# DLRM tower: embedding gathers, pairwise dot products and a three-layer MLP

A Trainium2 kernel in raw Bass, and a series of changes to it. Each change is traced through the code, then its result is given.

The kernel works on tiles of 128 samples; the first tile and the last are written out and a `Fori` loop covers those between, with the later layers of each tile run one tile behind. Pool gathers 27 embedding rows per sample into `emb`, PE transposes them in 7 groups through the two banks of `ps_t`, and ACT and DVE split each fp32 value into an fp32r high part and a remainder. PE multiplies these parts by the split weights into `ps_acc`, forms the pairwise dot products from `emb_t`, and runs the second layer. In the first tile SP streams the weights through 6 stage slots that lie in `emb_t[:, 1]`, and ACT and DVE split them into `w_hi` and `w_lo`. Each engine runs its own instruction stream, and semaphores alone order one engine against another and against the DMAs.

## The inputs

The reference program's inputs, by name, type and shape:

~~~text
dense_ctx: float32 [2048, 16]
ids: int32 [2048, 27]
tbl_0: float32 [1000, 128]
tbl_1: float32 [12500, 128]
tbl_2: float32 [1250, 128]
tbl_3: float32 [125000, 128]
tbl_4: float32 [12500, 128]
tbl_5: float32 [1000, 128]
tbl_6: float32 [1000, 128]
tbl_7: float32 [12500, 128]
tbl_8: float32 [1250, 128]
tbl_9: float32 [12500, 128]
tbl_10: float32 [1250, 128]
tbl_11: float32 [12500, 128]
tbl_12: float32 [12500, 128]
tbl_13: float32 [12500, 128]
tbl_14: float32 [1250, 128]
tbl_15: float32 [1000, 128]
tbl_16: float32 [12500, 128]
tbl_17: float32 [12500, 128]
tbl_18: float32 [1000, 128]
tbl_19: float32 [1000, 128]
tbl_20: float32 [1000, 128]
tbl_21: float32 [1000, 128]
tbl_22: float32 [1000, 128]
tbl_23: float32 [1000, 128]
tbl_24: float32 [1000, 128]
tbl_25: float32 [1000, 128]
tbl_26: float32 [1000, 128]
W_top1: float32 [3823, 512]
b_top1: float32 [512]
W_top2: float32 [512, 256]
b_top2: float32 [256]
W_top3: float32 [256, 1]
~~~

## The kernel

This version passes the check below.

~~~python
import concourse.bass as bass
from concourse import mybir
from contextlib import ExitStack
def dlrm_tower_kernel(nc, dense_ctx, ids, tables, w_top1, b_top1, w_top2, b_top2, w_top3, out):
    fp32 = mybir.dt.float32
    fp32r = mybir.dt.float32r
    i32 = mybir.dt.int32
    ALU = mybir.AluOpType
    ACT = mybir.ActivationFunctionType
    P = 128
    BATCH, NF = ids.shape
    D = tables[0].shape[1]
    NCTX = dense_ctx.shape[1]
    K1, H1 = w_top1.shape
    H2 = w_top2.shape[1]
    TILES = BATCH // P
    NPAIR = NF * (NF - 1) // 2
    NCOL = NPAIR + NCTX
    assert D == P and K1 == NF * D + NCOL and TILES % 2 == 0 and H1 == 512
    GF = 4
    GROUPS = [list(range(f, min(f + GF, NF))) for f in range(0, NF, GF)]
    NG = len(GROUPS)
    assert NG % 2 == 1
    COL_CHUNKS = [(c, min(P, NCOL - c)) for c in range(0, NCOL, P)]
    FULL = NCOL // P
    W1_CHUNKS = NF + len(COL_CHUNKS)
    K2 = H1 // P
    PER = H1 // H2
    W_CHUNKS = W1_CHUNKS + K2 // PER
    STAGES = 6
    Q = 32
    R = NF - 1
    HALF = Q // 2
    ctx = ExitStack()
    with ctx:
        def sb(name, shape, dt=fp32):
            return ctx.enter_context(nc.sbuf_tensor(name, shape, dt))
        def ps(name, shape):
            return ctx.enter_context(nc.psum_tensor(name, shape, fp32))
        def sem(name):
            return ctx.enter_context(nc.semaphore(name))
        w_hi = sb("w_hi", [P, W_CHUNKS, H1], fp32r)
        w_lo = sb("w_lo", [P, W_CHUNKS, H1], fp32r)
        emb = sb("emb", [P, NF * D])
        emb_t = sb("emb_t", [P, 2, NF * P])
        emb_hi = sb("emb_hi", [P, 2, GF * P], fp32r)
        emb_lo = sb("emb_lo", [P, 2, GF * P], fp32r)
        idx = sb("idx", [P, 2, NF], i32)
        ident = sb("ident", [P, P])
        gram = sb("gram", [P, R, Q])
        cols = sb("cols", [P, 2, NCOL])
        cols_hi = sb("cols_hi", [P, len(COL_CHUNKS) * P], fp32r)
        cols_lo = sb("cols_lo", [P, len(COL_CHUNKS) * P], fp32r)
        h1 = sb("h1", [P, H1])
        h1_hi = sb("h1_hi", [P, H1], fp32r)
        h1_lo = sb("h1_lo", [P, H1], fp32r)
        h2 = sb("h2", [P, H2])
        h2_w = sb("h2_w", [P, H2])
        y = sb("y", [P, 2])
        b1_rows = sb("b1_rows", [P, H1])
        b2_rows = sb("b2_rows", [P, H2])
        w3_rows = sb("w3_rows", [P, H2])
        stage = emb_t[:, 1, 0:STAGES * H1].rearrange("p (s n) -> p s n", s=STAGES)
        ps_t = ps("ps_t", [P, 2, GF * P])
        ps_acc = ps("ps_acc", [P, 2, H1])
        ps_gram = ps("ps_gram", [P, 2, 512])
        ps_late = ps("ps_late", [P, 512])
        ps_h2 = ps("ps_h2", [P, 512])
        s_ids = [sem(f"s_ids{p}") for p in range(2)]
        s_ctx = [sem(f"s_ctx{p}") for p in range(2)]
        s_const = sem("s_const")
        s_w_raw = [sem(f"s_w_raw{s}") for s in range(STAGES)]
        s_gather = [sem(f"s_gather{g}") for g in range(NG)]
        s_started = sem("s_started")
        s_zero = sem("s_zero")
        s_ident = sem("s_ident")
        s_gram_clear = sem("s_gram_clear")
        s_w_hi = sem("s_w_hi")
        s_w_lo = sem("s_w_lo")
        s_emb_t = sem("s_emb_t")
        s_emb_x = sem("s_emb_x")
        s_emb_lo = sem("s_emb_lo")
        s_emb_mm = sem("s_emb_mm")
        s_gram = sem("s_gram")
        s_gram_out = sem("s_gram_out")
        s_cols = sem("s_cols")
        s_cols_t = sem("s_cols_t")
        s_cols_hi = sem("s_cols_hi")
        s_cols_lo = sem("s_cols_lo")
        s_acc = sem("s_acc")
        s_h1 = sem("s_h1")
        s_h1_t = sem("s_h1_t")
        s_h1_hi = sem("s_h1_hi")
        s_h1_lo = sem("s_h1_lo")
        s_l2 = sem("s_l2")
        s_h2 = sem("s_h2")
        s_y = sem("s_y")
        s_stored = [sem(f"s_stored{p}") for p in range(2)]
        LAST = (TILES - 1, TILES // 2 - 1, 1)
        def over_tiles(eng, tile):
            tile((0, 0, 0), None)
            with eng.Fori(0, TILES // 2 - 1) as i:
                tile((2 * i + 1, i, 1), (2 * i, i, 0))
                tile((2 * i + 2, i + 1, 0), (2 * i + 1, i, 1))
            tile(LAST, (LAST[0] - 1, LAST[1], 0))
        def is_first(t):
            return isinstance(t, int) and t == 0
        block = ctx.enter_context(nc.Block())
        @block.sync
        def _(sp):
            def load_ids(t, p):
                sp.dma_start(idx[:, p, :], ids[bass.ds(t * P, P), :]).then_inc(s_ids[p], 16)
            def load_ctx(t, p):
                sp.dma_start(cols[:, p, NPAIR:NCOL],
                             dense_ctx[bass.ds(t * P, P), :]).then_inc(s_ctx[p], 16)
            def load_weights(c):
                if c >= STAGES:
                    sp.wait_ge(s_w_lo, c - STAGES + 1)
                s = c % STAGES
                if c < W1_CHUNKS:
                    rows = min(P, K1 - c * P)
                    sp.dma_start(stage[0:rows, s, :],
                                 w_top1[c * P:c * P + rows, :]).then_inc(s_w_raw[s], 16)
                else:
                    k = (c - W1_CHUNKS) * PER
                    sp.dma_start(stage[:, s, :].rearrange("p (k n) -> p k n", k=PER),
                                 w_top2[k * P:(k + PER) * P, :].rearrange("(k p) n -> p k n", p=P)
                                 ).then_inc(s_w_raw[s], 16)
            def store(t, p):
                sp.wait_ge(s_y, t + 1)
                sp.dma_start(out[bass.ds(t * P, P), :], y[:, p:p + 1]).then_inc(s_stored[p], 16)
            load_ids(0, 0)
            load_weights(0)
            load_ids(1, 1)
            for c in range(1, W_CHUNKS):
                load_weights(c)
            def tile(t, p):
                sp.wait_ge(s_emb_t, NG * t)
                load_ids(t + 1, 1 - p)
                sp.wait_ge(s_cols_t, t)
                load_ctx(t + 1, 1 - p)
                store(t - 1, 1 - p)
            with sp.Fori(0, TILES // 2 - 1) as i:
                tile(2 * i + 1, 1)
                tile(2 * i + 2, 0)
            store(TILES - 2, 0)
            store(TILES - 1, 1)
            for p in range(2):
                sp.wait_ge(s_stored[p], 16 * (TILES // 2))
        @block.gpsimd
        def _(pool):
            pool.memset(ident[:, :], 0.0).then_inc(s_zero, 1)
            pool.wait_ge(s_zero, 1)
            pool.affine_select(out=ident[:, :], in_=ident[:, :], compare_op=ALU.not_equal, fill=1.0,
                               base=0, pattern=[[-1, P]], channel_multiplier=1).then_inc(s_ident, 1)
            def tile(now, before):
                t, u, p = now
                pool.wait_ge(s_ids[p], 16 * u + 16)
                for g, group in enumerate(GROUPS):
                    if not is_first(t):
                        pool.wait_ge(s_emb_t, NG * t - NG + g + 1)
                    pool.sem_inc(s_started, 1)
                    for f in group:
                        pool.indirect_dma_start(
                            out=emb[:, f * D:(f + 1) * D], out_offset=None, in_=tables[f],
                            in_offset=bass.IndirectOffsetOnAxis(ap=idx[:, p, f:f + 1], axis=0)
                        ).then_inc(s_gather[g], 16)
            over_tiles(pool, tile)
        @block.tensor
        def _(pe):
            def transpose_group(t, p, g):
                slot = (p + g) % 2
                group = GROUPS[g]
                pe.wait_ge(s_gather[g], (t + 1) * (16 * len(group)))
                if not (is_first(t) and g < 2):
                    pe.wait_ge(s_emb_lo, NG * t + g - 1)
                for n, f in enumerate(group):
                    last = pe.transpose(ps_t[:, slot, n * P:(n + 1) * P],
                                        emb[:, f * D:(f + 1) * D], ident[:, :])
                last.then_inc(s_emb_t, 1)
            def split_product(acc, x_hi, x_lo, c, lo, hi, start, stop):
                rows = x_hi.shape[0]
                pe.matmul(acc, x_hi, w_hi[0:rows, c, lo:hi], start=start, stop=False)
                pe.matmul(acc, x_hi, w_lo[0:rows, c, lo:hi], start=False, stop=False)
                return pe.matmul(acc, x_lo, w_hi[0:rows, c, lo:hi], start=False, stop=stop)
            def multiply_group(t, p, g):
                slot = (p + g) % 2
                if g == 0 and not is_first(t):
                    pe.wait_ge(s_h1, t - 1)
                pe.wait_ge(s_emb_lo, NG * t + g + 1)
                if is_first(t):
                    pe.wait_ge(s_w_lo, GROUPS[g][-1] + 1)
                for n, f in enumerate(GROUPS[g]):
                    last = split_product(ps_acc[:, p, :], emb_hi[:, slot, n * P:(n + 1) * P],
                                         emb_lo[:, slot, n * P:(n + 1) * P], f, 0, H1,
                                         start=(f == 0), stop=False)
                last.then_inc(s_emb_mm, 1)
            def gram_matrices(t, p):
                pe.wait_ge(s_emb_x, NG * t + NG)
                if is_first(t):
                    pe.wait_ge(s_gram_clear, 1)
                else:
                    pe.wait_ge(s_gram_out, t)
                for q in range(Q):
                    for j in range(P // Q):
                        sample = emb_t[:, p, j * Q + q:NF * P:P]
                        last = pe.matmul(
                            ps_gram[j * Q:j * Q + R, q // HALF, (q % HALF) * R:(q % HALF + 1) * R],
                            sample[:, 0:R], sample[:, 1:NF], start=True, stop=True,
                            tile_position=(0, j * Q))
                last.then_inc(s_gram, 1)
            def transpose_columns(t, u, p):
                pe.wait_ge(s_cols, t + 1)
                pe.wait_ge(s_ctx[p], 16 * u + 16)
                for n, (c, k) in enumerate(COL_CHUNKS):
                    last = pe.transpose(ps_late[0:k, n * P:(n + 1) * P], cols[:, p, c:c + k],
                                        ident[:, :])
                last.then_inc(s_cols_t, 1)
            def multiply_columns(t, p):
                pe.wait_ge(s_cols_hi, t + 1)
                pe.wait_ge(s_cols_lo, t + 1)
                for n, (c, k) in enumerate(COL_CHUNKS):
                    last = split_product(ps_acc[:, p, :], cols_hi[0:k, n * P:(n + 1) * P],
                                         cols_lo[0:k, n * P:(n + 1) * P], NF + n, 0, H1,
                                         start=False, stop=(n == len(COL_CHUNKS) - 1))
                last.then_inc(s_acc, 1)
            def transpose_h1(t):
                pe.wait_ge(s_h1, t + 1)
                for k in range(K2):
                    last = pe.transpose(ps_late[:, k * P:(k + 1) * P], h1[:, k * P:(k + 1) * P],
                                        ident[:, :])
                last.then_inc(s_h1_t, 1)
            def layer_2(t):
                pe.wait_ge(s_h1_hi, t + 1)
                pe.wait_ge(s_h1_lo, t + 1)
                if not is_first(t):
                    pe.wait_ge(s_h2, t)
                for k in range(K2):
                    last = split_product(ps_h2[:, 0:H2], h1_hi[:, k * P:(k + 1) * P],
                                         h1_lo[:, k * P:(k + 1) * P], W1_CHUNKS + k // PER,
                                         (k % PER) * H2, (k % PER + 1) * H2,
                                         start=(k == 0), stop=(k == K2 - 1))
                last.then_inc(s_l2, 1)
            def tile(now, before):
                t, u, p = now
                late = before is not None
                transpose_group(t, p, 0)
                transpose_group(t, p, 1)
                multiply_group(t, p, 0)
                transpose_group(t, p, 2)
                multiply_group(t, p, 1)
                if late:
                    transpose_columns(*before)
                transpose_group(t, p, 3)
                multiply_group(t, p, 2)
                if late:
                    multiply_columns(before[0], before[2])
                transpose_group(t, p, 4)
                multiply_group(t, p, 3)
                transpose_group(t, p, 5)
                multiply_group(t, p, 4)
                if late:
                    transpose_h1(before[0])
                transpose_group(t, p, 6)
                multiply_group(t, p, 5)
                if late:
                    layer_2(before[0])
                multiply_group(t, p, 6)
                gram_matrices(t, p)
                if not late:
                    pe.wait_ge(s_w_lo, W_CHUNKS)
            pe.wait_ge(s_ident, 1)
            over_tiles(pe, tile)
            transpose_columns(*LAST)
            multiply_columns(LAST[0], LAST[2])
            transpose_h1(LAST[0])
            layer_2(LAST[0])
        @block.scalar
        def _(act):
            def split_weights(c):
                rows = min(P, K1 - c * P) if c < W1_CHUNKS else P
                act.wait_ge(s_w_raw[c % STAGES], 16 * (c // STAGES + 1))
                act.activation(w_hi[0:rows, c, :], stage[0:rows, c % STAGES, :],
                               ACT.Copy).then_inc(s_w_hi, 1)
            def copy_group(t, p, g):
                slot = (p + g) % 2
                f, n = GROUPS[g][0], len(GROUPS[g]) * P
                act.wait_ge(s_emb_t, NG * t + g + 1)
                if not (is_first(t) and g < 2):
                    act.wait_ge(s_emb_mm, NG * t + g - 1)
                act.activation(emb_hi[:, slot, 0:n], ps_t[:, slot, 0:n], ACT.Copy)
                act.activation(emb_t[:, p, f * P:f * P + n], ps_t[:, slot, 0:n],
                               ACT.Copy).then_inc(s_emb_x, 1)
            def split_columns(t):
                act.wait_ge(s_cols_t, t + 1)
                if not is_first(t):
                    act.wait_ge(s_acc, t)
                act.activation(cols_hi[:, 0:FULL * P], ps_late[:, 0:FULL * P], ACT.Copy)
                k = NCOL - FULL * P
                act.activation(cols_hi[0:k, FULL * P:(FULL + 1) * P],
                               ps_late[0:k, FULL * P:(FULL + 1) * P],
                               ACT.Copy).then_inc(s_cols_hi, 1)
            def split_h1(t):
                act.wait_ge(s_h1_t, t + 1)
                if not is_first(t):
                    act.wait_ge(s_l2, t)
                act.activation(h1_hi[:, :], ps_late[:, :], ACT.Relu).then_inc(s_h1_hi, 1)
            act.dma_start(cols[:, 0, NPAIR:NCOL], dense_ctx[0:P, :]).then_inc(s_ctx[0], 16)
            act.dma_start(cols[:, 1, NPAIR:NCOL], dense_ctx[P:2 * P, :]).then_inc(s_ctx[1], 16)
            act.dma_start(b1_rows[:, :], b_top1.partition_broadcast(P)).then_inc(s_const, 16)
            act.dma_start(b2_rows[:, :], b_top2.partition_broadcast(P)).then_inc(s_const, 16)
            act.dma_start(w3_rows[:, :],
                          w_top3.rearrange("k o -> (k o)").partition_broadcast(P)
                          ).then_inc(s_const, 16)
            def tile(now, before):
                t, u, p = now
                if before is None:
                    for g, group in enumerate(GROUPS):
                        for c in group:
                            split_weights(c)
                        copy_group(t, p, g)
                    for c in range(NF, W_CHUNKS):
                        split_weights(c)
                    act.wait_ge(s_w_lo, W_CHUNKS)
                    return
                act.wait_ge(s_gram, t - 1)
                for g in range(NG):
                    copy_group(t, p, g)
                    if g == 2:
                        split_columns(before[0])
                    if g == 5:
                        split_h1(before[0])
            over_tiles(act, tile)
            split_columns(TILES - 1)
            split_h1(TILES - 1)
        @block.vector
        def _(dve):
            def split_weights(c):
                rows = min(P, K1 - c * P) if c < W1_CHUNKS else P
                dve.wait_ge(s_w_hi, c + 1)
                dve.tensor_tensor(w_lo[0:rows, c, :], stage[0:rows, c % STAGES, :],
                                  w_hi[0:rows, c, :].bitcast(fp32),
                                  ALU.subtract).then_inc(s_w_lo, 1)
            def split_group(t, p, g):
                slot = (p + g) % 2
                n = len(GROUPS[g]) * P
                dve.wait_ge(s_emb_x, NG * t + g + 1)
                dve.tensor_tensor(emb_lo[:, slot, 0:n], ps_t[:, slot, 0:n],
                                  emb_hi[:, slot, 0:n].bitcast(fp32),
                                  ALU.subtract).then_inc(s_emb_lo, 1)
            def move_gram(t):
                dve.wait_ge(s_gram, t + 1)
                dve.transpose(gram[:, :, :].rearrange("p g f -> p (g f)"),
                              ps_gram[:, :, 0:HALF * R].rearrange("p h (q g) -> p g h q", g=R)
                              ).then_inc(s_gram_out, 1)
            def pack_pairs(t, p, f_from, f_to):
                if f_from == 0:
                    dve.wait_ge(s_gram_out, t + 1)
                    if not is_first(t):
                        dve.wait_ge(s_cols_t, t)
                for f in range(f_from, f_to):
                    c = f * NF - f * (f + 1) // 2
                    last = dve.tensor_copy(cols[:, p, c:c + R - f], gram[:, f:R, f])
                if f_to == R:
                    last.then_inc(s_cols, 1)
            def split_columns(t):
                dve.wait_ge(s_cols_hi, t + 1)
                dve.tensor_tensor(cols_lo[:, 0:FULL * P], ps_late[:, 0:FULL * P],
                                  cols_hi[:, 0:FULL * P].bitcast(fp32), ALU.subtract)
                k = NCOL - FULL * P
                last = slice(FULL * P, (FULL + 1) * P)
                dve.tensor_tensor(cols_lo[0:k, last], ps_late[0:k, last],
                                  cols_hi[0:k, last].bitcast(fp32),
                                  ALU.subtract).then_inc(s_cols_lo, 1)
            def bias_h1(t, p):
                dve.wait_ge(s_acc, t + 1)
                if not is_first(t):
                    dve.wait_ge(s_h1_t, t)
                dve.tensor_tensor(h1[:, :], ps_acc[:, p, :], b1_rows[:, :],
                                  ALU.add).then_inc(s_h1, 1)
            def split_h1(t):
                dve.wait_ge(s_h1_hi, t + 1)
                dve.scalar_tensor_tensor(out=h1_lo[:, :], in0=ps_late[:, :], scalar=0.0,
                                         in1=h1_hi[:, :].bitcast(fp32), op0=ALU.max,
                                         op1=ALU.subtract).then_inc(s_h1_lo, 1)
            def layer_3(t, u, p):
                dve.wait_ge(s_l2, t + 1)
                dve.tensor_tensor(h2[:, :], ps_h2[:, 0:H2], b2_rows[:, :],
                                  ALU.add).then_inc(s_h2, 1)
                dve.wait_ge(s_h2, t + 1)
                if not is_first(t):
                    dve.wait_ge(s_stored[p], 16 * u)
                dve.scalar_tensor_tensor(out=h2_w[:, :], in0=h2[:, :], scalar=0.0,
                                         in1=w3_rows[:, :], op0=ALU.max, op1=ALU.mult,
                                         accum_out=y[:, p:p + 1]).then_inc(s_y, 1)
            def tile(now, before):
                t, u, p = now
                if before is None:
                    for g, group in enumerate(GROUPS):
                        for c in group:
                            split_weights(c)
                        split_group(t, p, g)
                    for c in range(NF, W_CHUNKS):
                        split_weights(c)
                    dve.wait_ge(s_const, 48)
                    return
                split_group(t, p, 0)
                move_gram(before[0])
                pack_pairs(before[0], before[2], 0, 12)
                split_group(t, p, 1)
                pack_pairs(before[0], before[2], 12, R)
                split_group(t, p, 2)
                split_columns(before[0])
                split_group(t, p, 3)
                bias_h1(before[0], before[2])
                split_group(t, p, 4)
                split_group(t, p, 5)
                split_h1(before[0])
                split_group(t, p, 6)
                layer_3(*before)
            dve.memset(ps_gram[:, :, :], 0.0).then_inc(s_gram_clear, 1)
            over_tiles(dve, tile)
            t, u, p = LAST
            move_gram(t)
            pack_pairs(t, p, 0, R)
            split_columns(t)
            bias_h1(t, p)
            split_h1(t)
            layer_3(t, u, p)
N_TABLES = 27
_INS = (["dense_ctx", "ids"] + [f"tbl_{i}" for i in range(N_TABLES)]
        + ["W_top1", "b_top1", "W_top2", "b_top2", "W_top3"])
def kernel(**inputs):
    import numpy as np
    import concourse.bacc as bacc
    from concourse.bass_utils import run_bass_kernel_spmd
    nc = bacc.Bacc("TRN2", target_bir_lowering=False, num_devices=1)
    arrays, aps = {}, {}
    for name in _INS:
        a = np.ascontiguousarray(inputs[name])
        arrays[f"in_{name}"] = a
        aps[name] = nc.dram_tensor(f"in_{name}", a.shape, mybir.dt.from_np(a.dtype),
                                   kind="ExternalInput").ap()
    batch = inputs["ids"].shape[0]
    out = nc.dram_tensor("out", (batch, 1), mybir.dt.float32, kind="ExternalOutput").ap()
    dlrm_tower_kernel(nc, aps["dense_ctx"], aps["ids"], [aps[f"tbl_{i}"] for i in range(N_TABLES)],
                      aps["W_top1"], aps["b_top1"], aps["W_top2"], aps["b_top2"], aps["W_top3"], out)
    r = run_bass_kernel_spmd(nc, [arrays], core_ids=[0])
    return r.results[0]["out"]
~~~

## The check

Each version is built for the chip and then run in the instruction-level simulator with its race detector on. The run must end, and the outputs must be finite and agree with the reference within bounds. A version can fail by a data race (a PSUM bank conflict among them), a semaphore race, a deadlock, NaN or inf, wrong values, a read of memory that it has not written, or a refusal by the build. The simulator fills memory that was never written with NaN and refuses most reads of bytes that still belong to an earlier tile.

## Change 1, to the kernel above

~~~diff
--- before.py
+++ after.py
@@ -78,6 +78,7 @@
         s_w_hi = sem("s_w_hi")
         s_w_lo = sem("s_w_lo")
         s_emb_t = sem("s_emb_t")
+        s_emb_hi = sem("s_emb_hi")
         s_emb_x = sem("s_emb_x")
         s_emb_lo = sem("s_emb_lo")
         s_emb_mm = sem("s_emb_mm")
@@ -115,6 +116,7 @@
                              dense_ctx[bass.ds(t * P, P), :]).then_inc(s_ctx[p], 16)
             def load_weights(c):
                 if c >= STAGES:
+                    sp.wait_ge(s_w_hi, c - STAGES + 1)
                     sp.wait_ge(s_w_lo, c - STAGES + 1)
                 s = c % STAGES
                 if c < W1_CHUNKS:
@@ -173,6 +175,7 @@
                 group = GROUPS[g]
                 pe.wait_ge(s_gather[g], (t + 1) * (16 * len(group)))
                 if not (is_first(t) and g < 2):
+                    pe.wait_ge(s_emb_x, NG * t + g - 1)
                     pe.wait_ge(s_emb_lo, NG * t + g - 1)
                 for n, f in enumerate(group):
                     last = pe.transpose(ps_t[:, slot, n * P:(n + 1) * P],
@@ -187,8 +190,10 @@
                 slot = (p + g) % 2
                 if g == 0 and not is_first(t):
                     pe.wait_ge(s_h1, t - 1)
+                pe.wait_ge(s_emb_hi, NG * t + g + 1)
                 pe.wait_ge(s_emb_lo, NG * t + g + 1)
                 if is_first(t):
+                    pe.wait_ge(s_w_hi, GROUPS[g][-1] + 1)
                     pe.wait_ge(s_w_lo, GROUPS[g][-1] + 1)
                 for n, f in enumerate(GROUPS[g]):
                     last = split_product(ps_acc[:, p, :], emb_hi[:, slot, n * P:(n + 1) * P],
@@ -219,6 +224,9 @@
             def multiply_columns(t, p):
                 pe.wait_ge(s_cols_hi, t + 1)
                 pe.wait_ge(s_cols_lo, t + 1)
+                if is_first(t):
+                    pe.wait_ge(s_w_hi, W1_CHUNKS)
+                    pe.wait_ge(s_w_lo, W1_CHUNKS)
                 for n, (c, k) in enumerate(COL_CHUNKS):
                     last = split_product(ps_acc[:, p, :], cols_hi[0:k, n * P:(n + 1) * P],
                                          cols_lo[0:k, n * P:(n + 1) * P], NF + n, 0, H1,
@@ -233,7 +241,10 @@
             def layer_2(t):
                 pe.wait_ge(s_h1_hi, t + 1)
                 pe.wait_ge(s_h1_lo, t + 1)
-                if not is_first(t):
+                if is_first(t):
+                    pe.wait_ge(s_w_hi, W_CHUNKS)
+                    pe.wait_ge(s_w_lo, W_CHUNKS)
+                else:
                     pe.wait_ge(s_h2, t)
                 for k in range(K2):
                     last = split_product(ps_h2[:, 0:H2], h1_hi[:, k * P:(k + 1) * P],
@@ -267,8 +278,6 @@
                     layer_2(before[0])
                 multiply_group(t, p, 6)
                 gram_matrices(t, p)
-                if not late:
-                    pe.wait_ge(s_w_lo, W_CHUNKS)
             pe.wait_ge(s_ident, 1)
             over_tiles(pe, tile)
             transpose_columns(*LAST)
@@ -288,7 +297,8 @@
                 act.wait_ge(s_emb_t, NG * t + g + 1)
                 if not (is_first(t) and g < 2):
                     act.wait_ge(s_emb_mm, NG * t + g - 1)
-                act.activation(emb_hi[:, slot, 0:n], ps_t[:, slot, 0:n], ACT.Copy)
+                act.activation(emb_hi[:, slot, 0:n], ps_t[:, slot, 0:n],
+                               ACT.Copy).then_inc(s_emb_hi, 1)
                 act.activation(emb_t[:, p, f * P:f * P + n], ps_t[:, slot, 0:n],
                                ACT.Copy).then_inc(s_emb_x, 1)
             def split_columns(t):
@@ -344,7 +354,7 @@
             def split_group(t, p, g):
                 slot = (p + g) % 2
                 n = len(GROUPS[g]) * P
-                dve.wait_ge(s_emb_x, NG * t + g + 1)
+                dve.wait_ge(s_emb_hi, NG * t + g + 1)
                 dve.tensor_tensor(emb_lo[:, slot, 0:n], ps_t[:, slot, 0:n],
                                   emb_hi[:, slot, 0:n].bitcast(fp32),
                                   ALU.subtract).then_inc(s_emb_lo, 1)
@@ -374,7 +384,9 @@
                                   ALU.subtract).then_inc(s_cols_lo, 1)
             def bias_h1(t, p):
                 dve.wait_ge(s_acc, t + 1)
-                if not is_first(t):
+                if is_first(t):
+                    dve.wait_ge(s_const, 48)
+                else:
                     dve.wait_ge(s_h1_t, t)
                 dve.tensor_tensor(h1[:, :], ps_acc[:, p, :], b1_rows[:, :],
                                   ALU.add).then_inc(s_h1, 1)
@@ -402,7 +414,6 @@
                         split_group(t, p, g)
                     for c in range(NF, W_CHUNKS):
                         split_weights(c)
-                    dve.wait_ge(s_const, 48)
                     return
                 split_group(t, p, 0)
                 move_gram(before[0])
~~~

The change adds s_emb_hi, lets split_group start on it instead of s_emb_x, adds s_emb_x and s_w_hi waits, and moves the PE's s_w_lo wait and DVE's s_const wait under is_first(t) tests. Two things are to be checked: whether ps_t has been read by both activations and split_group before transpose_group rewrites it, and whether s_const reaches 48 before DVE reads b1_rows, b2_rows and w3_rows.

`ps_t` is `[P, 2, GF * P]` in fp32, so one slot is 512 values, 2048 bytes, one PSUM bank on all 128 partitions. `copy_group` reads `ps_t[:, slot, 0:n]` twice: the first activation increments `s_emb_hi`, the second fills `emb_t` and increments `s_emb_x`. The rewrite is guarded, since `transpose_group` waits for `s_emb_x` and `s_emb_lo` at `NG * t + g - 1`, the group two back in the same slot. The two readers are not ordered. `dve.wait_ge(s_emb_hi, NG * t + g + 1)` releases `split_group` after the first activation, and nothing holds it until the second has finished with that bank. The Trainium skill's page "PSUM — Partial Sum Buffer" counts two reading engines on one bank and quadrant as a collision. Group 0 of the first tile meets it.

`s_const` receives 3 × 16 = 48, but its only wait is now under `is_first(t)` in `bias_h1`. The loop passes `2 * i`, which is no `int`, so the loop reads `b1_rows` unordered. This second fault comes later: the first tile calls no `bias_h1`.

Verdict: it fails with a data race.

Result: the version failed with a data race.

~~~text
PsumBankConflict: PSUM bank conflict (core 0): DVE READ(ps_t) and the earlier Activation READ(ps_t) both use PSUM bank 0, partitions 0-31, and nothing orders them: the earlier instruction is Activation instruction #11 and engine DVE is only synchronized with Activation instructions through #10. Two engines may not access one 2048-byte PSUM bank within the same 32-partition quadrant at the same time, reads included and whether or not their bytes overlap (here partitions 0-127 on Activation and 0-127 on DVE): the bank is one single-ported RAM per partition and the hardware does not arbitrate. On trn2 the NEFF runs to completion and NRT reports TRAINIUM_NC_ERROR_TYPE_PSUM_COLLISION (NRT_EXEC_COMPLETED_WITH_ERR, code 1004), a colliding read can return corrupted data and a colliding Activation or DVE write is mostly dropped; measured for every pairing of a PE write, an Activation read or write and a DVE read or write in one block, clean across quadrants and across banks. Order the two with a semaphore wait, or put them on different banks. (neuron-cc's scheduler fences such pairs, in a pass concourse does not run; Tile serializes the accesses to each PSUM bank.)
[cut]
~~~

## Change 2, to the kernel above

~~~diff
--- before.py
+++ after.py
@@ -115,6 +115,7 @@
                              dense_ctx[bass.ds(t * P, P), :]).then_inc(s_ctx[p], 16)
             def load_weights(c):
                 if c >= STAGES:
+                    sp.wait_ge(s_w_hi, c - STAGES + 1)
                     sp.wait_ge(s_w_lo, c - STAGES + 1)
                 s = c % STAGES
                 if c < W1_CHUNKS:
@@ -159,7 +160,6 @@
                 for g, group in enumerate(GROUPS):
                     if not is_first(t):
                         pool.wait_ge(s_emb_t, NG * t - NG + g + 1)
-                    pool.sem_inc(s_started, 1)
                     for f in group:
                         pool.indirect_dma_start(
                             out=emb[:, f * D:(f + 1) * D], out_offset=None, in_=tables[f],
~~~

The change makes load_weights also wait on s_w_hi before it refills a stage slot, and removes Pool's increment of s_started before each group's gathers. Two things are to be checked: whether the gathers into emb are ordered by s_ids and s_emb_t with no engine depending on s_started, and whether s_w_hi reaches c - STAGES + 1 without needing the load that waits for it.

`s_started` appears in its declaration and in Pool's `sem_inc`; no line waits for it. Before the gathers Pool waits for `s_ids[p]` at `16 * u + 16`, so `idx[:, p, :]` has landed, and after the first tile for `s_emb_t` at `NG * t - NG + g + 1`, so PE has transposed group g of the previous tile out of `emb`. PE in turn waits for `s_gather[g]` at 64 per tile, or 48 for the last group of three. Those waits order the gathers on both sides.

`load_weights(c)` with c ≥ 6 now waits for `s_w_hi` at c - 5, which ACT reaches after splitting chunks 0 to c - 6. Those loads stand earlier in SP's own stream. Between chunks ACT also passes `copy_group` g, ahead of chunk 4g + 4; that needs PE's product of group g - 2, whose weights are chunks below 4g - 4. Load c is in none of these. The `s_w_lo` wait already asks for as much, because DVE's subtraction of chunk c - 6 first waits for `s_w_hi` at c - 5.

Verdict: it passes the check.

Result: the version passed the check.

## Change 3, to the kernel above

~~~diff
--- before.py
+++ after.py
@@ -267,8 +267,6 @@
                     layer_2(before[0])
                 multiply_group(t, p, 6)
                 gram_matrices(t, p)
-                if not late:
-                    pe.wait_ge(s_w_lo, W_CHUNKS)
             pe.wait_ge(s_ident, 1)
             over_tiles(pe, tile)
             transpose_columns(*LAST)
~~~

The change removes the tensor engine's wait for s_w_lo to reach W_CHUNKS, which stood after gram_matrices in the first tile. Two things are to be checked: whether the w_hi and w_lo chunks that multiply_columns reads are complete once s_cols_hi and s_cols_lo are reached, and whether those that layer_2 reads are complete once s_h1_hi and s_h1_lo are reached.

`multiply_columns` reads chunks `NF + n`, from 27 up, and is called only after the first tile. It waits for `s_cols_hi` at `t + 1`, which ACT increments in `split_columns`. ACT gets there only past the end of its own first tile, where `act.wait_ge(s_w_lo, W_CHUNKS)` stands. DVE increments `s_w_lo` once per chunk, so that count means every `w_lo` chunk is written. DVE's last subtraction waited for `s_w_hi` at `W_CHUNKS`, so every `w_hi` chunk is written too. The column products therefore follow all weight writes through ACT.

`layer_2` reads chunks `W1_CHUNKS + k // PER` and waits for `s_h1_hi`. ACT increments that in `split_h1`, which also lies behind the same `act.wait_ge(s_w_lo, W_CHUNKS)`, so the chain covers these chunks as well.

Chunks 0 to 26 keep their own wait: `multiply_group` in the first tile asks for `GROUPS[g][-1] + 1`, which ends at 27, and later tiles reread the same chunks.

Verdict: it passes the check.

Result: the version passed the check.

## Change 4, on top of change 3

~~~diff
--- before.py
+++ after.py
@@ -115,6 +115,7 @@
                              dense_ctx[bass.ds(t * P, P), :]).then_inc(s_ctx[p], 16)
             def load_weights(c):
                 if c >= STAGES:
+                    sp.wait_ge(s_w_hi, c - STAGES + 1)
                     sp.wait_ge(s_w_lo, c - STAGES + 1)
                 s = c % STAGES
                 if c < W1_CHUNKS:
@@ -372,7 +373,9 @@
                                   ALU.subtract).then_inc(s_cols_lo, 1)
             def bias_h1(t, p):
                 dve.wait_ge(s_acc, t + 1)
-                if not is_first(t):
+                if is_first(t):
+                    dve.wait_ge(s_const, 48)
+                else:
                     dve.wait_ge(s_h1_t, t)
                 dve.tensor_tensor(h1[:, :], ps_acc[:, p, :], b1_rows[:, :],
                                   ALU.add).then_inc(s_h1, 1)
@@ -400,7 +403,6 @@
                         split_group(t, p, g)
                     for c in range(NF, W_CHUNKS):
                         split_weights(c)
-                    dve.wait_ge(s_const, 48)
                     return
                 split_group(t, p, 0)
                 move_gram(before[0])
~~~

The change adds an s_w_hi wait to load_weights and moves the vector engine's s_const wait from the end of its first tile into bias_h1, under is_first(t). Two things are to be checked: whether s_w_hi reaches c - STAGES + 1 without needing the load that waits for it, and whether s_const reaches 48 before bias_h1 and layer_3 read b1_rows, b2_rows and w3_rows.

ACT increments `s_w_hi` once per chunk, and `load_weights(c)` now asks for c - 5 of them, chunks 0 to c - 6. Their loads precede load c in SP's stream, and DVE's subtraction of chunk c - 6, which the old `s_w_lo` wait requires, itself waits for `s_w_hi` at c - 5. The added wait asks for nothing new and closes no circle.

Three DMAs issued by ACT fill `b1_rows`, `b2_rows` and `w3_rows`, each adding 16 to `s_const`. The only wait for 48 now stands in `bias_h1` under `is_first(t)`, which demands `isinstance(t, int) and t == 0`. The first tile returns before any `bias_h1`. Sample tile 0 reaches it from the loop, as `before[0]` = `2 * i`, a run-time value, so the `else` branch is emitted: `s_h1_t` at t, and no `s_const`.

DVE thus adds `b1_rows` with no wait on the DMA that writes it. The Trainium skill's page "DMA: Bandwidth & Descriptors" makes the completion semaphore the proof that data has landed. `layer_3` reads the other two rows equally unordered, but `bias_h1` precedes it.

Verdict: it fails with a data race.

Result: the version failed with a data race.

~~~text
RaceCondition: Single-core race (core 0)
READ(b1_rows) without proper synchronization with prior op WRITE(b1_rows) that updates s_const to 16, but this READ only waited on s_const >= 0. The prior op is SDMA packets on HWDGE queue of Activation (qActDynamicHW) engines 0,1,2,3,4,5,6,7,8,9,10,11,12,13,14,15 (#2 on engine 0).
Prior Instruction I-1896 : ACT DMACopy out=[dt.float32@b1_rows_set:[[512, 128], [1, 512]]] in=[dt.float32@in_b_top1_set:[[0, 128], [1, 512]]] queue=qActDynamicHW mode=Copy oob_is_err=True cce_op=AluOpType.bypass single_packet=False ant_dge_precooked=True  update:S[s_const]+=16
[cut]
~~~

## Change 5, to the kernel above

~~~diff
--- before.py
+++ after.py
@@ -115,6 +115,7 @@
                              dense_ctx[bass.ds(t * P, P), :]).then_inc(s_ctx[p], 16)
             def load_weights(c):
                 if c >= STAGES:
+                    sp.wait_ge(s_w_hi, c - STAGES + 1)
                     sp.wait_ge(s_w_lo, c - STAGES + 1)
                 s = c % STAGES
                 if c < W1_CHUNKS:
@@ -189,6 +190,7 @@
                     pe.wait_ge(s_h1, t - 1)
                 pe.wait_ge(s_emb_lo, NG * t + g + 1)
                 if is_first(t):
+                    pe.wait_ge(s_w_hi, GROUPS[g][-1] + 1)
                     pe.wait_ge(s_w_lo, GROUPS[g][-1] + 1)
                 for n, f in enumerate(GROUPS[g]):
                     last = split_product(ps_acc[:, p, :], emb_hi[:, slot, n * P:(n + 1) * P],
@@ -219,6 +221,9 @@
             def multiply_columns(t, p):
                 pe.wait_ge(s_cols_hi, t + 1)
                 pe.wait_ge(s_cols_lo, t + 1)
+                if is_first(t):
+                    pe.wait_ge(s_w_hi, W1_CHUNKS)
+                    pe.wait_ge(s_w_lo, W1_CHUNKS)
                 for n, (c, k) in enumerate(COL_CHUNKS):
                     last = split_product(ps_acc[:, p, :], cols_hi[0:k, n * P:(n + 1) * P],
                                          cols_lo[0:k, n * P:(n + 1) * P], NF + n, 0, H1,
@@ -233,7 +238,10 @@
             def layer_2(t):
                 pe.wait_ge(s_h1_hi, t + 1)
                 pe.wait_ge(s_h1_lo, t + 1)
-                if not is_first(t):
+                if is_first(t):
+                    pe.wait_ge(s_w_hi, W_CHUNKS)
+                    pe.wait_ge(s_w_lo, W_CHUNKS)
+                else:
                     pe.wait_ge(s_h2, t)
                 for k in range(K2):
                     last = split_product(ps_h2[:, 0:H2], h1_hi[:, k * P:(k + 1) * P],
@@ -267,8 +275,6 @@
                     layer_2(before[0])
                 multiply_group(t, p, 6)
                 gram_matrices(t, p)
-                if not late:
-                    pe.wait_ge(s_w_lo, W_CHUNKS)
             pe.wait_ge(s_ident, 1)
             over_tiles(pe, tile)
             transpose_columns(*LAST)
~~~

The change adds s_w_hi waits to load_weights and multiply_group, puts s_w_hi and s_w_lo waits under is_first(t) in multiply_columns and layer_2, and removes the first tile's closing s_w_lo wait. Two things are to be checked: whether every w_hi and w_lo chunk is written before multiply_columns and layer_2 read it, and whether multiply_group's s_w_hi counts are reached without later PE work.

`multiply_columns` and `layer_2` put their new waits under `is_first(t)`, and the loop passes t as `2 * i` or `2 * i + 1`, neither an `int`, so the loop emits neither pair. What remains includes `s_cols_hi` for the first and `s_h1_hi` for the second. ACT increments both after its first tile, which ends in `act.wait_ge(s_w_lo, W_CHUNKS)`. That count is one per chunk, so all `w_lo` chunks are written. DVE's last subtraction had waited for `s_w_hi` at `W_CHUNKS`, so all `w_hi` chunks are too. Both readers stand behind every weight write.

`multiply_group` asks for `s_w_hi` at 4, 8, 12, 16, 20, 24 and 27. ACT splits the chunks of group g before `copy_group` g. The `s_emb_lo` wait just above needs DVE's `split_group` g, hence `s_emb_x` from that same copy, so the count has been reached by then. The copy needs PE's transposes of group g and, through `s_emb_mm`, the product of group g - 2; both precede `multiply_group` g in PE's stream. SP's added wait asks for c - 5 chunks, whose loads precede load c.

Verdict: it passes the check.

Result: the version passed the check.

## Change 6, on top of change 5

~~~diff
--- before.py
+++ after.py
@@ -190,7 +190,6 @@
                     pe.wait_ge(s_h1, t - 1)
                 pe.wait_ge(s_emb_lo, NG * t + g + 1)
                 if is_first(t):
-                    pe.wait_ge(s_w_hi, GROUPS[g][-1] + 1)
                     pe.wait_ge(s_w_lo, GROUPS[g][-1] + 1)
                 for n, f in enumerate(GROUPS[g]):
                     last = split_product(ps_acc[:, p, :], emb_hi[:, slot, n * P:(n + 1) * P],
@@ -238,10 +237,7 @@
             def layer_2(t):
                 pe.wait_ge(s_h1_hi, t + 1)
                 pe.wait_ge(s_h1_lo, t + 1)
-                if is_first(t):
-                    pe.wait_ge(s_w_hi, W_CHUNKS)
-                    pe.wait_ge(s_w_lo, W_CHUNKS)
-                else:
+                if not is_first(t):
                     pe.wait_ge(s_h2, t)
                 for k in range(K2):
                     last = split_product(ps_h2[:, 0:H2], h1_hi[:, k * P:(k + 1) * P],
@@ -275,6 +271,8 @@
                     layer_2(before[0])
                 multiply_group(t, p, 6)
                 gram_matrices(t, p)
+                if not late:
+                    pe.wait_ge(s_w_lo, W_CHUNKS)
             pe.wait_ge(s_ident, 1)
             over_tiles(pe, tile)
             transpose_columns(*LAST)
@@ -380,7 +378,9 @@
                                   ALU.subtract).then_inc(s_cols_lo, 1)
             def bias_h1(t, p):
                 dve.wait_ge(s_acc, t + 1)
-                if not is_first(t):
+                if is_first(t):
+                    dve.wait_ge(s_const, 48)
+                else:
                     dve.wait_ge(s_h1_t, t)
                 dve.tensor_tensor(h1[:, :], ps_acc[:, p, :], b1_rows[:, :],
                                   ALU.add).then_inc(s_h1, 1)
~~~

The change removes the s_w_hi and s_w_lo waits from layer_2 and the s_w_hi wait from multiply_group, restores the PE's first-tile s_w_lo wait, and adds an s_const wait under is_first(t) in bias_h1. Two things are to be checked: whether s_w_lo alone covers the w_hi chunks that multiply_group reads, and whether s_const reaches 48 before bias_h1 reads b1_rows.

`multiply_group` in the first tile keeps `s_w_lo` at `GROUPS[g][-1] + 1`: 4, 8, up to 27. DVE adds one per chunk, in order c = 0, 1, 2, and its queue is strict FIFO. Its subtraction for chunk c reads `w_hi` and starts only after `dve.wait_ge(s_w_hi, c + 1)`, which ACT's write of that chunk supplies. So `s_w_lo` at n means that chunks 0 to n - 1 are written in both tensors. `layer_2` is called only after the first tile, past the PE wait for `s_w_lo` at `W_CHUNKS`. That wait cannot deadlock: ACT and DVE reach the last chunk with PE's seven transposed groups and the products of groups 0 to 4, all ahead of it.

`s_const` receives 3 × 16 = 48. DVE's first tile still ends in `dve.wait_ge(s_const, 48)` before its `return`, and every call of `bias_h1` and `layer_3` comes after that tile. The added wait under `is_first(t)` is not emitted in the loop, where t is `2 * i` or `2 * i + 1`; there the `else` branch keeps the `s_h1_t` wait. The bias rows have landed before DVE reads them.

Verdict: it passes the check.

Result: the version passed the check.

## Change 7, on top of change 6

~~~diff
--- before.py
+++ after.py
@@ -115,7 +115,6 @@
                              dense_ctx[bass.ds(t * P, P), :]).then_inc(s_ctx[p], 16)
             def load_weights(c):
                 if c >= STAGES:
-                    sp.wait_ge(s_w_hi, c - STAGES + 1)
                     sp.wait_ge(s_w_lo, c - STAGES + 1)
                 s = c % STAGES
                 if c < W1_CHUNKS:
@@ -220,9 +219,6 @@
             def multiply_columns(t, p):
                 pe.wait_ge(s_cols_hi, t + 1)
                 pe.wait_ge(s_cols_lo, t + 1)
-                if is_first(t):
-                    pe.wait_ge(s_w_hi, W1_CHUNKS)
-                    pe.wait_ge(s_w_lo, W1_CHUNKS)
                 for n, (c, k) in enumerate(COL_CHUNKS):
                     last = split_product(ps_acc[:, p, :], cols_hi[0:k, n * P:(n + 1) * P],
                                          cols_lo[0:k, n * P:(n + 1) * P], NF + n, 0, H1,
~~~

The change removes the s_w_hi wait from load_weights, and the s_w_hi and s_w_lo waits under is_first(t) from multiply_columns. Two things are to be checked: whether the scalar and vector engines have both read a stage slot before load_weights refills it, and whether the w_hi and w_lo chunks from NF on are complete before multiply_columns reads them.

Load c, from c = 6 on, refills slot `c % STAGES`, last used by chunk c - 6. It waits for `s_w_lo` at c - 5. DVE increments that once per chunk from a strict FIFO queue, so chunk c - 6 has been subtracted and DVE's read of the slot is over. The subtraction itself had waited for `s_w_hi` at c - 5, which ACT's activation of chunk c - 6 supplies after reading the same slot. Both readers are done before the DMA writes, with `s_w_lo` alone.

The two waits taken from `multiply_columns` were under `is_first(t)`, and in the loop t is `2 * i` or `2 * i + 1`, no `int`, so the loop never held them. The version it starts from has, in PE's first tile, `if not late:` followed by `pe.wait_ge(s_w_lo, W_CHUNKS)`. Every call of `multiply_columns` is under `if late:` or after `over_tiles`, so it lies behind that wait. The count covers all `w_lo` chunks, and DVE's last subtraction waited for `s_w_hi` at `W_CHUNKS`, so chunks 27 and up are complete in both tensors.

Verdict: it passes the check.

Result: the version passed the check.
